# A change to a kernel

A Trainium2 kernel in Tile for eight cores. Each change is traced through the code before it is run; then its result is given, and at the end why.

## The inputs

From the reference program:

~~~python
kernel_name = 'mk_sandwich_d1_jaxref_r4_7a4c79'
_drawn_inputs = setup_float32
def setup_float32(seed: int=0):
    np.random.seed(seed)
    _w = jnp.asarray
    def _L0_attn_setup():
        import jax, jax.numpy as jnp
        import numpy as np
        B, N, D = (8, 256, 256)
        H = 16
        HD = D // H
        key = jax.random.key(0)
        ks = jax.random.split(key, 5)
        s = 0.02
        return {'x': jax.random.normal(ks[0], (B, N, D), dtype=jnp.float32), 'w_attn': jax.random.normal(ks[1], (D, 3 * D), dtype=jnp.float32) * s, 'b_attn': jnp.zeros((3 * D,), dtype=jnp.float32), 'w_proj': jax.random.normal(ks[2], (D, D), dtype=jnp.float32) * s, 'b_proj': jnp.zeros((D,), dtype=jnp.float32)}
    _L0_attn_in = _L0_attn_setup()
    def _L0_ffn_setup():
        import jax, jax.numpy as jnp
        import numpy as np
        D_IN, D_HID = (256, 1024)
        def _ternary(key, shape):
            return jax.random.randint(key, shape, -1, 2).astype(jnp.float32)
        def _tlin(x, w, s):
            return jnp.einsum('bsi,oi->bso', x, w) * s
        key = jax.random.key(0)
        ks = jax.random.split(key, 12)
        inv = lambda fan: 1.0 / np.sqrt(fan).astype(np.float32)
        return {'x': jax.random.normal(ks[0], (4, 512, D_IN), dtype=jnp.float32), 'w1_w': _ternary(ks[1], (D_HID, D_IN)), 'w1_s': jax.random.uniform(ks[2], (D_HID,), dtype=jnp.float32) * inv(D_IN), 'w2_w': _ternary(ks[3], (D_HID, D_IN)), 'w2_s': jax.random.uniform(ks[4], (D_HID,), dtype=jnp.float32) * inv(D_IN), 'h1_w': _ternary(ks[5], (D_HID, D_HID)), 'h1_s': jax.random.uniform(ks[6], (D_HID,), dtype=jnp.float32) * inv(D_HID), 'h2_w': _ternary(ks[7], (D_HID, D_HID)), 'h2_s': jax.random.uniform(ks[8], (D_HID,), dtype=jnp.float32) * inv(D_HID), 'w3_w': _ternary(ks[9], (D_IN, D_HID)), 'w3_s': jax.random.uniform(ks[10], (D_IN,), dtype=jnp.float32) * inv(D_HID)}
    _L0_ffn_in = _L0_ffn_setup()
    _d = {'L0_attn_x': _L0_attn_in['x'], 'L0_attn_w_attn': _L0_attn_in['w_attn'], 'L0_attn_b_attn': _L0_attn_in['b_attn'], 'L0_attn_w_proj': _L0_attn_in['w_proj'], 'L0_attn_b_proj': _L0_attn_in['b_proj'], 'L0_ffn_w1_w': _L0_ffn_in['w1_w'], 'L0_ffn_w1_s': _L0_ffn_in['w1_s'], 'L0_ffn_w2_w': _L0_ffn_in['w2_w'], 'L0_ffn_w2_s': _L0_ffn_in['w2_s'], 'L0_ffn_h1_w': _L0_ffn_in['h1_w'], 'L0_ffn_h1_s': _L0_ffn_in['h1_s'], 'L0_ffn_h2_w': _L0_ffn_in['h2_w'], 'L0_ffn_h2_s': _L0_ffn_in['h2_s'], 'L0_ffn_w3_w': _L0_ffn_in['w3_w'], 'L0_ffn_w3_s': _L0_ffn_in['w3_s']}
    _x0 = _d['L0_attn_x']
    _d['L0_attn_x'] = jax.random.normal(jax.random.fold_in(jax.random.key(0), 1), (1, 4096, 256), dtype=_x0.dtype)
    del _x0
    return _d
def setup_float32(seed=0):
    import zlib
    import numpy as np
    out = dict(_drawn_inputs(seed))
    spreads = {'L0_attn_b_attn': (0.0, 0.1), 'L0_attn_b_proj': (0.0, 0.1)}
    factors = {}
    for name, (base, spread) in spreads.items():
        noise = np.random.default_rng([zlib.crc32(name.encode()), seed]).standard_normal(out[name].shape)
        drawn = base * np.exp(spread * noise) if base else spread * noise
        out[name] = jnp.asarray(drawn.astype(out[name].dtype))
    for name, factor in factors.items():
        out[name] = (out[name] * factor).astype(out[name].dtype)
    return out
def setup_inputs():
    return {k: jnp.asarray(v).astype(jnp.bfloat16) for k, v in setup_float32(0).items()}
~~~

## The kernel

This version passes the check below.

~~~python
import numpy as np
import ml_dtypes
from contextlib import ExitStack
import concourse.bass as bass
from concourse import mybir
BF = mybir.dt.bfloat16
F32 = mybir.dt.float32
ACT = mybir.ActivationFunctionType
ALU = mybir.AluOpType
ENG = mybir.EngineType
CORES = ("core_a", "core_b", "hbm")
GROUPS = [list(range(8))]
D = 256
EPS = 1e-5
CHUNKS = [(0, 256), (256, 384), (384, 512)]
BUDGET = 2048
SAFE_SCORE = 60.0
SAFE_ROW = (SAFE_SCORE * 4.0 / 257.0) ** 2 / 16.0
END = "end"
HOLD = "hold"
LOCK = "lock"
def input_shard_spec():
    return {
        "L0_ffn_w1_w": (CORES, None),
        "L0_ffn_w2_w": (CORES, None),
        "L0_ffn_h1_w": (CORES, None),
        "L0_ffn_h2_w": (CORES, None),
        "L0_ffn_w3_w": (None, CORES),
        "L0_ffn_w1_s": (CORES,),
        "L0_ffn_w2_s": (CORES,),
        "L0_ffn_h1_s": (CORES,),
        "L0_ffn_h2_s": (CORES,),
    }
def _masks():
    k = np.arange(128)[:, None]
    jj = np.arange(16)[None, :]
    return np.stack([(k <= 8 * jj + r) for r in range(8)]).astype(ml_dtypes.bfloat16)
def _slack():
    return (8 * np.arange(128)[:, None] + 7 - np.arange(1032)[None, :]).astype(np.float32)
PACKED = (0,)
def _stream():
    out, cur, fill = [], [], 0
    for ci, (c0, c1) in enumerate(CHUNKS):
        d0, d1 = c0 // 16, c1 // 16
        kbs = [0] + list(range(max(d0, 1), d1)) + list(range(1, d0))
        total = sum(c1 - max(c0, 16 * kb) for kb in kbs)
        cap = 512 if ci in PACKED else -(-total // (-(-total // 512) * 16)) * 16
        for Q in range(4):
            if cur and ci not in PACKED:
                out.append((cur, fill))
                cur, fill = [], 0
            for kb in kbs:
                lo = max(c0, 16 * kb)
                if kb == 0 and cur and fill + c1 - c0 > cap:
                    out.append((cur, fill))
                    cur, fill = [], 0
                while lo < c1:
                    n = min(c1 - lo, cap - fill)
                    cur.append((ci, Q, kb, lo, n, fill, kb == 0 and lo == c0, kb == kbs[-1], kb == kbs[-1] and lo + n == c1))
                    fill += n
                    lo += n
                    if fill == cap:
                        out.append((cur, fill))
                        cur, fill = [], 0
    if cur:
        out.append((cur, fill))
    return out
def kernel(tc, ins, outs):
    nc = tc.nc
    x = ins["L0_attn_x"]
    out = outs[0]
    pid = nc.sync.partition_id()
    iddram = nc.inline_tensor(np.eye(128).astype(ml_dtypes.bfloat16), name="kident")
    mdram = nc.inline_tensor(_masks(), name="kmasks")
    bdram = nc.inline_tensor(np.kron(np.eye(8), np.ones((16, 16))).astype(ml_dtypes.bfloat16), name="kblk")
    fdram = nc.inline_tensor(_slack(), name="kslack")
    with ExitStack() as es:
        P1 = es.enter_context(tc.tile_pool(name="persist", bufs=1))
        PW = es.enter_context(tc.tile_pool(name="work", bufs=3))
        PP = es.enter_context(tc.tile_pool(name="probs", bufs=6))
        OP = es.enter_context(tc.tile_pool(name="psO", bufs=1, space=bass.MemoryType.PSUM))
        MP = es.enter_context(tc.tile_pool(name="psM", bufs=1, space=bass.MemoryType.PSUM))
        eS = ExitStack()
        SP = eS.enter_context(tc.tile_pool(name="psS", bufs=3, space=bass.MemoryType.PSUM))
        e0 = ExitStack()
        P0 = e0.enter_context(tc.tile_pool(name="early", bufs=1))
        def st(nm="s"):
            return SP.tile([128, 2, 512], F32, tag="s", name=nm)
        def mt(nm):
            return MP.tile([128, 512], F32, tag="m", name=nm)[:]
        def ot():
            return OP.tile([128, 512], F32, tag="po", name="po")
        xkv = P0.tile([128, 4, D], BF, name="xkv")
        nc.sync.dma_start(out=xkv[:], in_=x[0].rearrange("(c t p) d -> c p t d", c=8, p=128)[bass.ds(pid, 1)].rearrange("o p t d -> (o p) t d"))
        xq = P1.tile([128, 4, D], BF, name="xq")
        nc.sync.dma_start(out=xq[:], in_=x[0].rearrange("(t p r) d -> r p t d", r=8, p=128)[bass.ds(pid, 1)].rearrange("o p t d -> (o p) t d"))
        dmask = P1.tile([128, 16], BF, name="dmask")
        nc.sync.dma_start(out=dmask[:], in_=mdram[bass.ds(pid, 1)].rearrange("o p f -> (o p) f"))
        wa = P0.tile([128, 2, 768], BF, name="wa")
        nc.scalar.dma_start(out=wa[:], in_=ins["L0_attn_w_attn"][:, :].rearrange("(c p) f -> p c f", p=128))
        ba = P0.tile([1, 768], BF, name="ba")
        nc.scalar.dma_start(out=ba[:], in_=ins["L0_attn_b_attn"][:].unsqueeze(0))
        ident = P1.tile([128, 128], BF, name="ident")
        nc.scalar.dma_start(out=ident[:], in_=iddram[:, :])
        blk = P0.tile([128, 128], BF, name="blk")
        nc.scalar.dma_start(out=blk[:], in_=bdram[:, :])
        wraw = P0.tile([128, 2816], BF, name="wraw")
        nc.sync.dma_start(out=wraw[:, 0:256], in_=ins["L0_ffn_w1_w"][:, :])
        nc.sync.dma_start(out=wraw[:, 256:512], in_=ins["L0_ffn_w2_w"][:, :])
        nc.sync.dma_start(out=wraw[:, 512:1536], in_=ins["L0_ffn_h1_w"][:, :])
        nc.sync.dma_start(out=wraw[:, 1536:2560], in_=ins["L0_ffn_h2_w"][:, :])
        nc.sync.dma_start(out=wraw[:, 2560:2816].rearrange("p (a i) -> p a i", a=2), in_=ins["L0_ffn_w3_w"][:, :].rearrange("(a p) i -> p a i", p=128))
        wp = P1.tile([128, 4, D], BF, name="wp")
        scol = P0.tile([128, 6], BF, name="scol")
        scf = P0.tile([128, 6], F32, name="scf")
        diag = P0.tile([128, 6, 128], BF, name="diag")
        vaug = [P1.tile([128, 32, 8, 32], BF, name=f"vaug{o}") for o in range(2)]
        qT = P1.tile([128, 4, 512], BF, name="qT")
        kown = P0.tile([128, 4, 512], BF, name="kown")
        vown = P0.tile([128, 2, 4, 128], BF, name="vown")
        wown = P0.tile([128, 2816], BF, name="wown")
        kall = P1.tile([128, 4, 8, 512], BF, name="kall")
        vall = [P0.tile([128, 8, 512], BF, name=f"vall{o}") for o in range(2)]
        wall = P1.tile([128, 8, 2816], BF, name="wall")
        two_ones = float(np.array([0x3F803F80], np.uint32).view(np.float32)[0])
        ALL = slice(0, 128)
        def ln_stats(src_list, parts=None):
            n = len(src_list)
            parts = parts or [ALL] * n
            r = parts[0] if n == 1 else ALL
            st6 = PW.tile([128, n, 6], F32, tag="st6", name="st6")
            mv = PW.tile([128, n, 2], F32, tag="mv", name="mv")
            if any(p != r for p in parts):
                nc.vector.memset(mv[:], 1.0)
            for i, s in enumerate(src_list):
                nc.vector.bn_stats(st6[parts[i], i, :], s)
            for i, s in enumerate(src_list):
                nc.vector.bn_aggr(mv[parts[i], i, :], st6[parts[i], i, :])
            ve = PW.tile([128, n], F32, tag="ve", name="ve")
            nc.vector.tensor_scalar(ve[r], mv[r, :, 1], EPS, None, ALU.add)
            rs = PW.tile([128, n], F32, tag="rs", name="rs")
            nc.gpsimd.tensor_tensor(rs[r], ve[r], mhalf[r, 0:n], op=ALU.pow)
            return mv, rs
        def normalize(dst, src, mv, rs, t, eng=None, r=ALL):
            (eng or nc.vector).tensor_scalar(dst, src, mv[r, t, 0:1], rs[r, t:t + 1], ALU.subtract, ALU.mult)
        mhalf = P1.tile([128, 8], F32, name="mhalf")
        mxq = P1.tile([128, 2], F32, name="mxq")
        ones = P1.tile([1, 128], BF, name="ones")
        warm = P1.tile([128, 128], BF, name="warm")
        wqk = P0.tile([128, 2, 2, 16, 32], BF, name="wqk")
        brow = P0.tile([1, 2, 16, 32], BF, name="brow")
        bcol = P0.tile([128, 2, 4], F32, name="bcol")
        onec = P0.tile([128, 1], BF, name="onec")
        bq4 = P0.tile([128, 4], F32, name="bq4")
        flag = P0.tile([1, 1], mybir.dt.int32, name="flag")
        xT = {}
        def spin(n, late=False):
            if n == 0:
                return
            pw = ot()[:] if late else mt("spin")
            for _ in range(n):
                nc.tensor.matmul(pw[:, 0:128], lhsT=warm[:], rhs=warm[:], start=True, stop=True)
        xnt = {}
        def norm(nm, src, mv, rs):
            xnt[nm] = []
            for t in range(4):
                xn = PW.tile([128, D], BF, tag="xn", name="xn", bufs=4)
                normalize(xn[:], src[:, t, :], mv, rs, t)
                xnt[nm].append(xn)
        def trans(nm, h, eng):
            if h == 0:
                xT[nm] = P0.tile([128, 2, 512], BF, name="xT_" + nm)
            ps = st()
            pt = ps[:].rearrange("p a b -> p (a b)").bitcast(BF)
            for i in range(2):
                for c in range(2):
                    nc.tensor.transpose(pt[:, 256 * i + 128 * c:256 * i + 128 * c + 128], xnt[nm][2 * h + i][:, 128 * c:128 * c + 128], ident[:])
            o_ = xT[nm][:, :, 256 * h:256 * h + 256].rearrange("p c (i f) -> p i c f", i=2)
            i_ = pt[:, 0:512].rearrange("p (i c f) -> p i c f", i=2, c=2)
            if eng == "s":
                nc.scalar.copy(o_, i_)
            else:
                nc.vector.tensor_copy(o_, i_)
        def qk(which, nm, Q, dst, eng):
            ps = st()
            for h in range(2):
                for c in range(2):
                    nc.tensor.matmul(ps[:, 0, 256 * h:256 * h + 256], lhsT=wqk[:, which, c, 4 * Q:4 * Q + 4, :].rearrange("p h d -> p (h d)"), rhs=xT[nm][:, c, 256 * h:256 * h + 256], start=(c == 0), stop=(c == 1))
            b = bcol[:, which, Q:Q + 1]
            if which == 0 and eng == "v":
                nc.vector.tensor_scalar(dst, ps[:, 0, :], b, 0.25, ALU.add, ALU.mult)
            elif which == 0:
                nc.scalar.activation(dst, ps[:, 0, :], ACT.Identity, bias=bq4[:, Q:Q + 1], scale=0.25)
            elif eng == "v":
                nc.vector.tensor_scalar(dst, ps[:, 0, :], b, None, ALU.add)
            else:
                nc.scalar.activation(dst, ps[:, 0, :], ACT.Identity, bias=b)
        def vproj(tt):
            ps = st()
            for i in range(2):
                t = 2 * tt + i
                for c in range(2):
                    nc.tensor.matmul(ps[:, i, 0:256], lhsT=xT["kv"][:, c, 128 * t:128 * t + 128], rhs=wa[:, c, 512:768], start=(c == 0), stop=(c == 1))
            (nc.vector.tensor_copy if tt else nc.scalar.copy)(vown[:, :, 2 * tt:2 * tt + 2, :].rearrange("p o t f -> p t o f"), ps[:, :, 0:256].rearrange("p t (o f) -> p t o f", o=2))
        with tc.manual_schedule(engines={ENG.PE, ENG.Activation, ENG.DVE, ENG.Pool}):
            nc.vector.memset(warm[:], 0.0)
            nc.vector.memset(ones[:], 1.0)
            nc.vector.memset(mhalf[:], -0.5)
            nc.vector.memset(onec[:], 1.0)
            nc.vector.memset(brow[:], 0.0)
            nc.vector.memset(brow[:, 1, :, 16:17], 1.0)
            nc.gpsimd.memset(wqk[:], 0.0)
            for o in range(2):
                nc.gpsimd.memset(vaug[o][:].rearrange("p k h d -> p (k h) d")[:, :, 16:32].bitcast(F32), two_ones)
            spin(38)
            nc.scalar.copy(brow[:, :, :, 0:16], ba[:, 0:512].rearrange("p (t h d) -> p t h d", t=2, d=16))
            for c in range(2):
                nc.scalar.copy(wqk[:, :, c, :, 0:16], wa[:, c, 0:512].rearrange("p (t h d) -> p t h d", t=2, d=16))
            pg = ot()[:].rearrange("p (a b) -> p a b", a=2)
            for which in range(2):
                for o in range(2):
                    f0 = 256 * which + 128 * o
                    dst = pg[:, which, 128 * o:128 * o + 128]
                    for c in range(2):
                        nc.tensor.matmul(dst, lhsT=wa[:, c, f0:f0 + 128], rhs=wa[:, c, f0:f0 + 128], start=(c == 0), stop=False)
                    nc.tensor.matmul(dst, lhsT=ba[:, f0:f0 + 128], rhs=ba[:, f0:f0 + 128], start=False, stop=True)
            pb = st()
            for which in range(2):
                for Q in range(4):
                    nc.tensor.matmul(pb[:, 0, 4 * which + Q:4 * which + Q + 1], lhsT=brow[:, which, 4 * Q:4 * Q + 4, :].rearrange("p h d -> p (h d)"), rhs=ones[:, 0:1], start=True, stop=True)
            nc.scalar.copy(bcol[:].rearrange("p w q -> p (w q)"), pb[:, 0, 0:8])
            nc.scalar.mul(bq4[:], pb[:, 0, 0:4], 0.25)
            spin(18)
            mvk, rsk = ln_stats([xkv[:, t, :] for t in range(4)])
            mvq, rsq = ln_stats([xq[:, t, :] for t in range(4)])
            norm("kv", xkv, mvk, rsk)
            trans("kv", 0, "s")
            spin(6)
            trans("kv", 1, "s")
            spin(9)
            norm("q", xq, mvq, rsq)
            qk(1, "kv", 0, kown[:, 0, :], "s")
            gq = P0.tile([128, 256], F32, name="gq")
            nc.vector.tensor_tensor(gq[:].rearrange("p (o f) -> p o f", o=2), pg[:, 0, 0:256].rearrange("p (o f) -> p o f", o=2), blk[:].unsqueeze(1).broadcast_to([128, 2, 128]), op=ALU.mult)
            gg = P0.tile([128, 256], F32, name="gg")
            nc.vector.tensor_tensor(gg[:], gq[:], pg[:, 1, 0:256], op=ALU.mult)
            gr = P0.tile([128, 2], F32, name="gr")
            nc.vector.tensor_reduce(gr[:], gg[:].rearrange("p (o f) -> p o f", o=2), axis=mybir.AxisListType.X, op=ALU.add)
            okf = P0.tile([128, 2], BF, name="okf")
            nc.vector.tensor_scalar(okf[:], gr[:], SAFE_ROW, None, ALU.is_le)
            trans("q", 0, "s")
            vproj(0)
            trans("q", 1, "v")
            vproj(1)
            pf = st()
            for o in range(2):
                nc.tensor.matmul(pf[0:1, 0, 0:1], lhsT=okf[:, o:o + 1], rhs=onec[:], start=(o == 0), stop=(o == 1))
            nc.vector.tensor_copy(flag[:], pf[0:1, 0, 0:1])
            qk(0, "q", 0, qT[:, 0, :], "v")
            qk(1, "kv", 1, kown[:, 1, :], "v")
            qk(0, "q", 1, qT[:, 1, :], "s")
            qk(1, "kv", 2, kown[:, 2, :], "v")
            qk(0, "q", 2, qT[:, 2, :], "s")
            last_t = CHUNKS[-1][0] // 128
            nc.vector.tensor_copy(mxq[:, 0:1], mvq[:, last_t, 0:1])
            nc.vector.tensor_scalar(mxq[:, 1:2], mvq[:, last_t, 1:2], EPS, None, ALU.add)
            nsafe = nc.values_load(flag[0:1, 0:1], min_val=0, max_val=256)
            qk(1, "kv", 3, kown[:, 3, :], "v")
            qk(0, "q", 3, qT[:, 3, :], "s")
        order = [("k", 0), ("v", 0), ("k", 1), ("k", 2), ("v", 1), ("k", 3)]
        with tc.collective(replica_groups=GROUPS, shared_outs=[kall[:]] + [t[:] for t in vall], sems=6) as cc:
            for i, (nm, a) in enumerate(order):
                dst = kall[:, a] if nm == "k" else vall[a][:]
                src = kown[:, a, :] if nm == "k" else vown[:, a, :, :].rearrange("p a f -> p (a f)")
                cc.remote_dma_broadcast_einops(dst, src, remote_sem=cc.sems[i], repeat="R p f -> S p R f")
            for i, (nm, a) in enumerate(order):
                cc.wait_inc(cc.sems[i], 16, acquire=[kall[:, a] if nm == "k" else vall[a][:]])
        with tc.If(nsafe < 256, preferred_fallthrough_block=False):
            slack = wqk[:].rearrange("p a c h d -> p (a c h d)").bitcast(F32)
            pen = wown[:, 0:2048].bitcast(F32)
            sm = xT["kv"][:].rearrange("p c f -> p (c f)").bitcast(F32)
            mneg = xT["q"][:, 0, 0:128]
            mx = PW.tile([128, 8], F32, tag="mx", name="mx", bufs=1)
            mm1 = PW.tile([128, 1], F32, tag="mm1", name="mm1", bufs=1)
            rowm = PW.tile([128, 4], F32, tag="rowm", name="rowm", bufs=1)
            nc.vector.memset(rowm[:], 0.0)
            for p in range(4):
                nc.vector.memset(rowm[32 * p:32 * p + 32, p:p + 1], 1.0)
            qz = [xT["q"][:, 1, 128 * p:128 * p + 128] for p in range(4)]
            tcol = PW.tile([128, 4], F32, tag="tcol", name="tcol", bufs=1)
            nc.sync.dma_start(out=slack, in_=fdram[:, bass.ds(7 - pid, 1024)])
            for t in range(4):
                nc.vector.memset(tcol[:, t:t + 1], 1024.0 * t)
            nc.vector.memset(mneg, 0.0)
            qv = qT[:].rearrange("p q (t f) -> p (q t) f", t=4)
            with tc.For_i(0, 4, 1) as Q:
                with tc.For_i(0, 4, 1) as t:
                    qd = qv[:, bass.ds(4 * Q + t, 1), :].rearrange("p o f -> p (o f)")
                    for p in range(4):
                        nc.vector.tensor_scalar(qz[p], qd, rowm[:, p:p + 1], None, ALU.mult)
                    for g in range(4):
                        nc.vector.tensor_scalar(pen, slack, tcol[:, bass.ds(t, 1)], -1024.0 * g, ALU.add, ALU.add)
                        nc.vector.tensor_scalar(pen, pen, 0.0, 1e30, ALU.min, ALU.mult)
                        for p in range(4):
                            ps = st()
                            for i in range(2):
                                nc.tensor.matmul(ps[:, i, :], lhsT=qz[p], rhs=kall[:, bass.ds(Q, 1), 2 * g + i, :].rearrange("p o f -> p (o f)"), start=True, stop=True)
                            for i in range(2):
                                nc.vector.tensor_tensor(sm, ps[:, i, :], pen[:, 512 * i:512 * i + 512], op=ALU.add)
                                nc.vector.tensor_reduce(mx[:, 4 + i:5 + i], sm, axis=mybir.AxisListType.X, op=ALU.max)
                            if g == 0:
                                nc.vector.tensor_tensor(mx[:, p:p + 1], mx[:, 4:5], mx[:, 5:6], op=ALU.max)
                            else:
                                nc.vector.tensor_tensor(mx[:, 6:7], mx[:, 4:5], mx[:, 5:6], op=ALU.max)
                                nc.vector.tensor_tensor(mx[:, p:p + 1], mx[:, p:p + 1], mx[:, 6:7], op=ALU.max)
                    for p in range(4):
                        nc.vector.tensor_scalar(mneg[:, 32 * p + 16:32 * p + 17], mx[:, p:p + 1], -1.0, None, ALU.mult)
                    ps = st()
                    pt = ps[:].rearrange("p a b -> p (a b)").bitcast(BF)
                    nc.tensor.transpose(pt[:, 0:128], mneg, ident[:])
                    nc.vector.tensor_tensor(qd, qd, pt[:, 0:128], op=ALU.add)
        nc.gpsimd.memset(wp[:], 0.0)
        for p in range(4):
            nc.sync.dma_start(out=wp[32 * p:32 * p + 16, :, :], in_=ins["L0_attn_w_proj"][:, :].rearrange("(q p d) f -> p d q f", p=4, d=16)[p])
        nc.sync.dma_start(out=wp[16:17, 0, :], in_=ins["L0_attn_b_proj"][:].unsqueeze(0))
        bv = P0.tile([128, 4], BF, name="bv")
        nc.gpsimd.memset(bv[:], 0.0)
        for p in range(4):
            nc.sync.dma_start(out=bv[32 * p:32 * p + 16, :], in_=ins["L0_attn_b_attn"][512:768].rearrange("(q p d) -> p d q", p=4, d=16)[p], allow_slow_non_contiguous=True)
        nc.sync.dma_start(out=bv[16:17, 0:1], in_=onec[0:1, 0:1])
        brow2 = brow[:, 0].rearrange("p h d -> p (h d)").rearrange("p (i f) -> p i f", i=2)
        for i, nm in enumerate(["w1_s", "w2_s", "h1_s", "h2_s"]):
            nc.sync.dma_start(out=scol[:, i:i + 1], in_=ins["L0_ffn_" + nm][:].unsqueeze(1), allow_slow_non_contiguous=True)
        nc.sync.dma_start(out=scol[:, 4:6], in_=ins["L0_ffn_w3_s"][:].rearrange("(a p) -> p a", p=128), allow_slow_non_contiguous=True)
        def vcopy(o, r0, r1):
            nc.vector.tensor_copy(vaug[o][:, 4 * r0:4 * r1, :, 0:16], vall[o][:, r0:r1, :].rearrange("p r (t h d) -> p (r t) h d", h=8, d=16))
        def setup():
            nc.vector.tensor_copy(scf[:], scol[:])
            nc.vector.tensor_scalar(scf[:, 1:2], scf[:, 1:2], 0.5, None, ALU.mult)
            for i in range(6):
                nc.vector.tensor_scalar(diag[:, i, :], ident[:], scf[:, i:i + 1], None, ALU.mult)
            kind = [0] * 2 + [1] * 2 + [2] * 8 + [3] * 8 + [4, 5]
            for g in range(0, 22, 4):
                n = min(4, 22 - g)
                pt = mt("wt")
                for i in range(g, g + n):
                    nc.tensor.matmul(pt[:, 128 * (i - g):128 * (i - g) + 128], lhsT=wraw[:, 128 * i:128 * i + 128], rhs=diag[:, kind[i], :], start=True, stop=True)
                nc.vector.tensor_copy(wown[:, 128 * g:128 * g + 128 * n], pt[:, 0:128 * n])
                yield END
            for r in range(0, 4, 2):
                vcopy(1, r, r + 2)
                yield END
            for o in range(2):
                for r in (4, 6):
                    vcopy(o, r, r + 2)
                    yield END
            for c in range(2):
                h = slice(128 * c, 128 * c + 128)
                ps = mt("bp")
                for Q in range(4):
                    nc.tensor.matmul(ps[0:1, 0:128], lhsT=bv[:, Q:Q + 1], rhs=wp[:, Q, h], start=(Q == 0), stop=(Q == 3))
                nc.vector.tensor_copy(brow2[:, 0, h], ps[0:1, 0:128])
                nc.vector.tensor_tensor(brow2[:, 1, h], ps[0:1, 0:128], brow2[:, 0, h], op=ALU.subtract)
                if c == 0:
                    yield END
            for i in range(2):
                nc.sync.dma_start(out=wp[16 + i:17 + i, 0, :], in_=brow2[:, i, :])
        shuf = [16 + (i % 16) for i in range(32)]
        rows = [[(t, slice(max(c0, 128 * t) - 128 * t, min(c1, 128 * t + 128) - 128 * t)) for t in range(c0 // 128, -(-c1 // 128))] for c0, c1 in CHUNKS]
        x1s = [P1.tile([128, len(a), D], F32, name=f"x1_{i}") for i, a in enumerate(rows)]
        aT = [P1.tile([128, 4, c1 - c0], BF, name=f"aT{i}") for i, (c0, c1) in enumerate(CHUNKS)]
        ofins = [P1.tile([128, len(a), D], BF, name=f"ofin{i}") for i, a in enumerate(rows)]
        class Tl:
            pass
        def make_tiles():
            ts = []
            for pieces, w in _stream():
                for pp in range(2):
                    t = Tl()
                    t.pieces, t.w, t.pp = pieces, w, pp
                    ts.append(t)
            return ts
        po_of = {}
        later = []
        def emit_S(t):
            t.s = st()
            for (_, Q, kb, lo, n, off, *_) in t.pieces:
                for i in range(2):
                    p = 2 * t.pp + i
                    nc.tensor.matmul(
                        t.s[:, i, off:off + n],
                        lhsT=kall[32 * p:32 * p + 32, Q, kb // 4, 128 * (kb % 4):128 * (kb % 4) + 128],
                        rhs=qT[32 * p:32 * p + 32, Q, lo:lo + n],
                        start=True, stop=True, tile_position=(32 * p, 0))
        def emit_E(t):
            t.pr = PP.tile([128, 2, 512], BF, tag="pr", name="pr")
            nc.scalar.activation(t.pr[:, :, 0:t.w], t.s[:, :, 0:t.w], ACT.Exp)
            for (_, _, kb, lo, n, off, *_) in t.pieces:
                a, b = max(lo, 16 * kb), min(lo + n, 16 * kb + 16)
                if a < b:
                    v = t.pr[:, :, off + a - lo:off + b - lo]
                    nc.vector.tensor_tensor(v, v, dmask[:, a - 16 * kb:b - 16 * kb].unsqueeze(1).broadcast_to([128, 2, b - a]), op=ALU.mult)
        def finish_heads(ci, Q):
            w = CHUNKS[ci][1] - CHUNKS[ci][0]
            end = ci == len(CHUNKS) - 1 and Q == 3
            po = po_of[ci, Q]
            oc = po
            if not end:
                oc = PW.tile([128, 256], F32, tag="oc", name="oc", bufs=2)
                nc.vector.tensor_copy(oc[:, 0:w], po[:, 0:w])
            rb = PW.tile([128, 256], F32, tag="rb", name="rb", bufs=2)
            nc.vector.stream_shuffle(rb[:, 0:w], oc[:, 0:w], shuf)
            def scale(a, b):
                nc.vector.reciprocal(rb[:, a:b], rb[:, a:b])
                nc.vector.tensor_tensor(aT[ci][:, Q, a:b], oc[:, a:b], rb[:, a:b], op=ALU.mult)
            if end:
                scale(0, w)
            else:
                later.extend(lambda a=a: scale(a, min(a + 128, w)) for a in range(0, w, 128))
        def emit_PV(ta, t, pieces):
            for k, (ci, Q, kb, lo, n, off, first, kend, done_) in enumerate(pieces):
                c0 = CHUNKS[ci][0]
                if first:
                    po_of[ci, Q] = ot()
                for p in range(4):
                    nc.tensor.matmul(
                        po_of[ci, Q][32 * p:32 * p + 32, lo - c0:lo - c0 + n],
                        lhsT=vaug[Q // 2][:, kb, 4 * (Q % 2) + p, :],
                        rhs=(ta, t)[p // 2].pr[:, p % 2, off:off + n],
                        start=first, stop=done_, tile_position=(0, 32 * p))
                if done_:
                    finish_heads(ci, Q)
                    if Q == 3 and ci < len(CHUNKS) - 1:
                        queue.append([ci, ffn(ci, False), 0])
                    return pieces[k + 1:]
            return []
        def ffn(ci, last):
            c0, c1 = CHUNKS[ci]
            w = c1 - c0
            nt = len(rows[ci])
            x1, ofin = x1s[ci], ofins[ci]
            pr = [r for _, r in rows[ci]]
            xqr = [xq[r, t, :] for t, r in rows[ci]]
            cl = [slice(128 * t + r.start - c0, 128 * t + r.stop - c0) for t, r in rows[ci]]
            def bank(nm):
                return tb(nm, last) if last or tail else mt(nm)
            def mm(dst, lhsT, rhs, k, n, pos=None):
                nc.tensor.matmul(dst, lhsT=lhsT, rhs=rhs, start=(k == 0), stop=(k == n - 1), **({"tile_position": (0, pos)} if pos is not None else {}))
            def rowmm(dst, t, lhsT, rhs, k, n):
                mm(dst[pr[t], 256 * t:256 * t + 256], lhsT, rhs, k, n, None if pr[t] == ALL else pr[t].start)
            def copy_rows(dst, src, eng):
                full = [t for t in range(nt) if pr[t] == ALL]
                if full:
                    eng(dst[:, 0:len(full), :], src[:, 0:256 * len(full)].rearrange("p (t f) -> p t f", t=len(full)))
                for t in range(nt):
                    if pr[t] != ALL:
                        eng(dst[pr[t], t, :], src[pr[t], 256 * t:256 * t + 256])
            ysb = None if last else PL.tile([128, nt, D], F32, tag=f"z{ci}", name="ysb", bufs=1)
            if not last:
                for _ in range(nt + 1):
                    yield -2
            if not last:
                yield LOCK
            py = bank("py")
            for t in range(nt):
                for Q in range(4):
                    if last and Q == 3:
                        yield -4
                    yield 256
                    rowmm(py, t, aT[ci][:, Q, cl[t]], wp[:, Q, :], Q, 4)
            if last:
                ysb = py[:, 0:256 * nt].rearrange("p (t f) -> p t f", t=nt)
            else:
                copy_rows(ysb, py, nc.vector.tensor_copy)
                yield END
            mv, rs = ln_stats([ysb[pr[t], t, :] for t in range(nt)], pr)
            yield -6 if last else -2
            eng = nc.vector if last else nc.gpsimd
            for t in range(nt):
                yn = PW.tile([128, D], F32, tag="ynl" if last else "yn", name="yn", bufs=1 if last else 2)
                r = pr[t]
                if last:
                    sm = PW.tile([128, 4], F32, tag="smal", name="sm", bufs=1)
                    nc.vector.scalar_tensor_tensor(yn[r], ysb[r, t, :], mv[r, t, 0:1], xqr[t], ALU.subtract, ALU.mult, accum_out=sm[r, 0:1])
                    nc.vector.tensor_scalar(sm[r, 1:2], sm[r, 0:1], 2.0 / D, None, ALU.mult)
                    nc.vector.tensor_scalar(yn[r], ysb[r, t, :], mv[r, t, 0:1], None, ALU.subtract)
                    nc.vector.scalar_tensor_tensor(sm[r, 2:3], mv[r, t, 1:2], rs[r, t:t + 1], sm[r, 1:2], ALU.mult, ALU.add)
                    nc.vector.scalar_tensor_tensor(sm[r, 3:4], sm[r, 2:3], rs[r, t:t + 1], mxq[r, 1:2], ALU.mult, ALU.add)
                    nc.vector.tensor_scalar(sm[r, 3:4], sm[r, 3:4], EPS, None, ALU.max)
                    rs2 = PW.tile([128, 1], F32, tag="rs2", name="rs2", bufs=1)
                    nc.gpsimd.tensor_tensor(rs2[r], sm[r, 3:4], mhalf[r, 0:1], op=ALU.pow)
                    nc.vector.scalar_tensor_tensor(x1[r, t, :], yn[r], rs[r, t:t + 1], xqr[t], ALU.mult, ALU.add)
                else:
                    normalize(yn[r], ysb[r, t, :], mv, rs, t, eng, r)
                    eng.tensor_tensor(x1[r, t, :], yn[r], xqr[t], op=ALU.add)
            for _ in range(0 if last else nt):
                yield -2
            if last:
                mv, rs = mxq[:].unsqueeze(1), rs2
            else:
                mv, rs = ln_stats([x1[pr[t], t, :] for t in range(nt)], pr)
            yield -7 if last else -2
            x2T = PL.tile([128, 2, w], BF, name=f"x2T{ci}")
            xns = []
            for t in range(nt):
                xn = PW.tile([128, D], BF, tag="xn", name="xn", bufs=4)
                normalize(xn[pr[t]], x1[pr[t], t, :], mv, rs, t, eng, pr[t])
                xns.append(xn)
            if last:
                calm.append(True)
            if not last:
                yield -2
                yield -3
            if not last:
                yield LOCK
            pt = bank("pt").bitcast(BF)
            for t in range(nt):
                for c in range(2):
                    yield 128
                    nc.tensor.transpose(pt[:, w * c + cl[t].start:w * c + cl[t].stop], xns[t][pr[t], 128 * c:128 * c + 128], ident[pr[t], pr[t]])
            nc.vector.tensor_copy(x2T[:], pt[:, 0:2 * w].rearrange("p (c f) -> p c f", c=2))
            yield -1 if last else END
            if last:
                hts = [PP.tile([128, 8, w], BF, tag="pr", name=f"hl{i}") for i in range(3)]
            else:
                hts = [PL.tile([128, 8, w], BF, tag=f"h{ci}", bufs=3, name=f"h{ci}_{i}") for i in range(2)]
            h0 = hts[1]
            G = 256 // w
            if last:
                for R0 in range(0, 8, G):
                    pu = [bank("pu"), bank("pv")]
                    for i in range(2):
                        for r in range(G):
                            for c in range(2):
                                yield w
                                mm(pu[i][:, r * w:r * w + w], wall[:, R0 + r, 256 * i + 128 * c:256 * i + 128 * c + 128], x2T[:, c, :], c, 2)
                    u, u2 = [a[:, 0:G * w].rearrange("p (r f) -> p r f", r=G) for a in pu]
                    g = PW.tile([128, G, w], F32, tag="gg", name="g", bufs=2)
                    nc.scalar.activation(g[:], u, ACT.Tanh, scale=0.5)
                    v = PW.tile([128, G, w], BF, tag="vv", name="v", bufs=3)
                    nc.scalar.copy(v[:], u2)
                    gb = PW.tile([128, G, w], BF, tag="gb", name="gb", bufs=3)
                    nc.vector.scalar_tensor_tensor(gb[:], g[:], 1.0, u, ALU.add, ALU.mult)
                    if R0:
                        nc.vector.tensor_tensor(h0[:, R0 - G:R0, :], prev[0][:], prev[1][:], op=ALU.mult)
                    prev = (gb, v)
                nc.vector.tensor_tensor(h0[:, 8 - G:8, :], prev[0][:], prev[1][:], op=ALU.mult)
                yield -4
            else:
                g = hts[0]
                rpb = min(4, 512 // w)
                nr = rpb // 2
                pre = PL.tile([128, 8, 2, w], BF, name=f"pre{ci}")
                def tanh(R):
                    nc.scalar.activation(g[:, R:R + 2 * nr, :], pre[:, R:R + 2 * nr, 0, :], ACT.Tanh, scale=0.5)
                def gate(R):
                    v = slice(R, R + 2 * nr)
                    nc.vector.scalar_tensor_tensor(pre[:, v, 0, :], g[:, v, :], 1.0, pre[:, v, 0, :], ALU.add, ALU.mult)
                    nc.vector.tensor_tensor(h0[:, v, :], pre[:, v, 0, :], pre[:, v, 1, :], op=ALU.mult)
                for R0 in range(0, 8, nr):
                    if R0 >= 3 * nr and R0 // nr % 2:
                        tanh(R0 - 3 * nr)
                    if R0 >= 4 * nr and R0 // nr % 2 == 0:
                        gate(R0 - 4 * nr)
                    yield LOCK
                    pu = bank("pu")
                    for r in range(nr):
                        for i in range(2):
                            o = (2 * r + i) * w
                            for c in range(2):
                                yield w
                                mm(pu[:, o:o + w], wall[:, R0 + r, 256 * i + 128 * c:256 * i + 128 * c + 128], x2T[:, c, :], c, 2)
                    nc.vector.tensor_copy(pre[:, R0:R0 + nr, :, :].rearrange("p r i f -> p (r i f)"), pu[:, 0:2 * nr * w])
                    yield END
                gate(8 - 4 * nr)
                yield -2
                tanh(8 - 2 * nr)
                yield -2
                gate(8 - 2 * nr)
                yield -2
            src = h0
            for li in range(2):
                if last:
                    dst = hts[2 - 2 * li]
                    for R0 in range(0, 8, G):
                        ph = bank("ph")
                        for R in range(R0, R0 + G):
                            for k in range(8):
                                b = 512 + 1024 * li + 128 * k
                                yield w
                                mm(ph[:, w * (R - R0):w * (R - R0) + w], wall[:, R, b:b + 128], src[:, k, :], k, 8)
                        nc.scalar.activation(dst[:, R0:R0 + G, :], ph[:, 0:G * w].rearrange("p (r f) -> p r f", r=G), ACT.Gelu)
                        yield END
                else:
                    dst = PL.tile([128, 8, w], BF, tag=f"h{ci}", bufs=3, name=f"h{li + 1}_{ci}")
                    prh = pre[:].rearrange("p r i f -> p (r i f)").rearrange("p (l r f) -> p l r f", l=2, r=8)[:, li]
                    kept = 0
                    for R0 in range(0, 8, rpb):
                        yield LOCK
                        ph = bank("ph")
                        for r in range(rpb):
                            R = R0 + r
                            for k in range(8):
                                b = 512 + 1024 * li + 128 * k
                                yield w
                                mm(ph[:, r * w:r * w + w], wall[:, R, b:b + 128], src[:, k, :], k, 8)
                        if tail:
                            if kept:
                                nc.scalar.activation(dst[:, 0:kept], prh[:, 0:kept], ACT.Gelu)
                                kept = 0
                            nc.scalar.activation(dst[:, R0:R0 + rpb, :], ph[:, 0:rpb * w].rearrange("p (r f) -> p r f", r=rpb), ACT.Gelu)
                        else:
                            nc.vector.tensor_copy(prh[:, R0:R0 + rpb, :], ph[:, 0:rpb * w].rearrange("p (r f) -> p r f", r=rpb))
                            kept = R0 + rpb
                        yield END
                    if (ci, li) == (0, 1) and kept:
                        held.append((dst, prh))
                        while held:
                            yield HOLD
                    else:
                        both = len(held)
                        for d, p in held:
                            nc.scalar.activation(d[:], p, ACT.Gelu)
                        held.clear()
                        if kept:
                            nc.scalar.activation(dst[:], prh, ACT.Gelu)
                        yield -20 if both else -12 if kept else -7
                src = dst
            z = None if last else PL.tile([128, nt, D], F32, tag=f"z{ci}", name="z", bufs=1)
            if not last:
                yield LOCK
            pz = bank("pz") if last else mt("pz")
            for t in range(nt):
                for k in range(8):
                    yield 256
                    rowmm(pz, t, src[:, k, cl[t]], wall[:, k, 2560:2816], k, 8)
            if last:
                z = pz[:, 0:256 * nt].rearrange("p (t f) -> p t f", t=nt)
            else:
                copy_rows(z, pz, nc.scalar.copy if tail else nc.vector.tensor_copy)
                yield END
            mv, rs = ln_stats([z[pr[t], t, :] for t in range(nt)], pr)
            for t in range(nt):
                if not last:
                    yield -1
                while near and not calm and not last:
                    yield HOLD
                zn = PW.tile([128, D], F32, tag="ynl" if last else "yn", name="zn", bufs=1 if last else 2)
                r = pr[t]
                if last:
                    nc.vector.tensor_scalar(zn[r], z[r, t, :], mv[r, t, 0:1], None, ALU.subtract)
                    nc.vector.scalar_tensor_tensor(ofin[r, t, :], zn[r], rs[r, t:t + 1], x1[r, t, :], ALU.mult, ALU.add)
                else:
                    normalize(zn[r], z[r, t, :], mv, rs, t, eng, r)
                    eng.tensor_tensor(ofin[r, t, :], zn[r], x1[r, t, :], op=ALU.add)
            yield END
        def gather(ci):
            oall = PL.tile([128, 8, len(rows[ci]), D], BF, name=f"oall{ci}")
            if ci == len(CHUNKS) - 1:
                ((t, r),) = rows[ci]
                parts = [(a, a + 32, 0, 1) for a in range(r.start, r.stop, 32)]
            elif any(r != ALL for _, r in rows[ci]):
                parts = [(r.start, r.stop, i, i + 1) for i, (t, r) in enumerate(rows[ci])]
            else:
                parts = [(0, 128, 0, len(rows[ci]))]
            with tc.collective(replica_groups=GROUPS, shared_outs=[oall[min(p[0] for p in parts):max(p[1] for p in parts)]], sems=len(parts)) as cc:
                for i, (a, b, u, v) in enumerate(parts):
                    cc.remote_dma_broadcast_einops(oall[a:b, :, u:v, :].rearrange("p r t d -> p r (t d)"), ofins[ci][a:b, u:v, :].rearrange("p t d -> p (t d)"), remote_sem=cc.sems[i], repeat="R p f -> S p R f")
                for i, (a, b, u, v) in enumerate(parts):
                    cc.wait_inc(cc.sems[i], 16, acquire=[oall[a:b, :, u:v, :]])
            for i, (a, b, u, v) in enumerate(parts):
                for t in range(u, v):
                    (nc.scalar if i % 2 else nc.sync).dma_start(out=out[0].rearrange("(t p r) d -> t p r d", p=128, r=8)[rows[ci][t][0], a:b], in_=oall[a:b, :, t, :])
        tail = []
        turn = [0, 0]
        def tb(nm, last):
            turn[last] += 1
            return TP.tile([128, 512], F32, tag=f"t{(1 + turn[1]) % 6 if last else turn[0] % 2}", name=nm)[:]
        held = []
        calm = []
        near = []
        owner = [None]
        tiles = make_tiles()
        n = len(tiles)
        queue = [[None, setup(), 0]]
        done = []
        def advance(e, budget, pe):
            while True:
                if e[2] is LOCK:
                    if not pe:
                        return "blocked", budget
                    if owner[0] is not None:
                        return HOLD, budget
                    owner[0] = e
                    e[2] = 0
                elif e[2]:
                    if not pe:
                        return "blocked", budget
                    if budget < e[2]:
                        return "spent", budget
                    budget -= e[2]
                    e[2] = 0
                try:
                    r = next(e[1])
                except StopIteration:
                    done.append(e[0])
                    queue.remove(e)
                    return "done", budget
                if r is LOCK:
                    e[2] = LOCK
                    continue
                if r is END or r is HOLD:
                    if r is END and owner[0] is e:
                        owner[0] = None
                    return r, budget
                if r <= 0:
                    return -r, budget
                e[2] = r
        def keep_clock(n):
            if n:
                sp = mt("hold")
                for _ in range(n):
                    nc.tensor.matmul(sp, lhsT=warm[:], rhs=wall[:, 0, 0:512], start=True, stop=True)
        def run_bg(budget):
            pe, idle = True, 0
            for e in sorted(queue, key=lambda e: e is not owner[0]):
                r, budget = advance(e, budget, pe)
                if r in ("end", "spent"):
                    pe = False
                elif r == HOLD:
                    idle = max(idle, 2)
                elif r not in ("done", "blocked"):
                    idle = max(idle, r)
            if owner[0] is None and (pe or idle >= 7):
                keep_clock(min(idle, int(budget) // 512 if idle < 7 else idle + 3))
        def step(j):
            if j >= n - 6:
                near.append(True)
            emit_E(tiles[j])
            emit_E(tiles[j + 1])
            if j == 0:
                vcopy(0, 0, 2)
                vcopy(0, 2, 4)
            for f in later[:1]:
                f()
            del later[:1]
            if j + 2 < n:
                emit_S(tiles[j + 2])
                emit_S(tiles[j + 3])
            rest = []
            if j >= 2:
                rest = emit_PV(tiles[j - 2], tiles[j - 1], tiles[j - 1].pieces)
            if 4 <= j < n - 2:
                run_bg(BUDGET if j < n - 4 else BUDGET // 2)
            if rest:
                emit_PV(tiles[j - 2], tiles[j - 1], rest)
        MANUAL = {ENG.PE, ENG.Activation, ENG.DVE}
        j = 0
        with tc.manual_schedule(engines=MANUAL):
            emit_S(tiles[0])
            emit_S(tiles[1])
            while queue:
                step(j)
                j += 2
        with tc.collective(replica_groups=GROUPS, shared_outs=[wall[:]], sems=1) as cc:
            cc.remote_dma_broadcast_einops(wall[:], wown[:], remote_sem=cc.sems[0], repeat="R p f -> S p R f")
            cc.wait_inc(cc.sems[0], 16, acquire=[wall[:]])
        e0.close()
        PL = es.enter_context(tc.tile_pool(name="late", bufs=1, reuse_waits="tile"))
        with tc.manual_schedule(engines=MANUAL | {ENG.Pool}):
            while j < n:
                step(j)
                j += 2
            emit_PV(tiles[n - 2], tiles[n - 1], tiles[n - 1].pieces)
            eS.close()
            TP = es.enter_context(tc.tile_pool(name="psT", bufs=1, space=bass.MemoryType.PSUM, reuse_waits="tile"))
            tail.append(True)
            fill = list(queue)
            e = [len(CHUNKS) - 1, ffn(len(CHUNKS) - 1, True), 0]
            queue.append(e)
            while e in queue:
                r, _ = advance(e, 1e9, True)
                if r == "done":
                    break
                n512 = 0 if r == "end" else r
                left = 512 * n512
                pe = n512 > 0
                for f in fill:
                    while f in queue:
                        k, left = advance(f, left, pe)
                        if k != "end" or left < 512:
                            break
                spin(int(left) // 128, True)
            while queue:
                run_bg(1e9)
        for ci in range(len(CHUNKS)):
            gather(ci)
~~~

## The check

Each version is built for the chip and then run in the instruction-level simulator with its race detector on. The run must end, and the outputs must be finite and agree with the reference within bounds. A version can fail by a data race, a semaphore race, a deadlock, NaN or inf, wrong values, a read of memory that it has not written, or a refusal by the build. The simulator fills memory that was never written with NaN and refuses most reads of bytes that still belong to an earlier tile. Tile gives a tile its slot at its first write; tiles of one tag take their slots in the order in which the code first writes them, while other ready work may be reordered; a deadlock over slots is found when the kernel is built.

## Change 1, to the kernel above

~~~diff
--- before.py
+++ after.py
@@ -37,7 +37,7 @@
     return np.stack([(k <= 8 * jj + r) for r in range(8)]).astype(ml_dtypes.bfloat16)
 def _slack():
     return (8 * np.arange(128)[:, None] + 7 - np.arange(1032)[None, :]).astype(np.float32)
-PACKED = (0,)
+PACKED = (0,2)
 def _stream():
     out, cur, fill = [], [], 0
     for ci, (c0, c1) in enumerate(CHUNKS):
@@ -675,7 +675,7 @@
         turn = [0, 0]
         def tb(nm, last):
             turn[last] += 1
-            return TP.tile([128, 512], F32, tag=f"t{(1 + turn[1]) % 6 if last else turn[0] % 2}", name=nm)[:]
+            return TP.tile([128, 512], F32, tag=f"t{2 + turn[1] % 4 if last else turn[0] % 2}", name=nm)[:]
         held = []
         calm = []
         near = []
~~~

### Trace

1. The diff.
 - Hunk 1: `PACKED = (0,2)`. Chunk 2 (384, 512) gets `cap = 512` and loses its flush at each `Q`. This changes `pieces`, `w`, tile count `n`, the score banks `t.s`, `pr`, `po`, and where `near` and the tail begin.
 - Hunk 2: the last chunk's `tb` tags change from `t{(1+turn[1])%6}` to `t{2+turn[1]%4}`. The others keep t0/t1. This touches the PSUM pool `psT`.

2. The stream by hand. Chunk 0 totals 2176 columns per Q: Q0 leaves fill 128, Q1 256, Q2 384. At Q3, 384+256>512 flushes, and Q3 leaves 128. That gives 18 tiles, as before; chunk 1 still flushes the 128.
 Chunk 1 totals 128+576+1920=2624, cap 448, 6 tiles per Q, and Q3 leaves 2624-2240=384.
 Chunk 2 no longer flushes that remainder. Its kb 0 needs 384+128=512, not above 512, so it joins chunk 1's last tile and fills it exactly.
 Chunk 2 totals 128+576+2944=3648 per Q. Q0 has 3520 left: 6×512+448. At Q1, 448+128>512 flushes. Q1 leaves 64, Q2 128, Q3 192. That is 7+7+7+7+1=29 tiles against 32. The stream falls from 74 to 71 and `n` from 148 to 142, still even.

3. Does a tile mixing chunks 1 and 2 index wrongly? `emit_S` uses absolute `lo:lo + n`; `emit_E` masks per piece with `16 * kb`; `emit_PV` takes `c0 = CHUNKS[ci][0]` per piece. All offsets are multiples of 16 and at most 512, so each score output stays in one bank, and columns 0 to `t.w` are all written before Exp. Closed.

4. Could a group start on part of its columns? `start=first` clears the bank's bits over its quadrants (the Trainium skill's PSUM page), so kb 0 must cover all 128 columns at once. The flush `fill + c1 - c0 > cap` keeps kb 0 whole: offsets 384, 0, 64, 128. Later kbs add within those columns. Each (ci, Q) has its own `ot()`, so groups do not share an open bank.

5. The mixed tile in `emit_PV`: the done piece of (1,3) calls `finish_heads(1,3)`, appends `ffn(1)` and returns the kb 0 piece of (2,0) as `rest`. `run_bg` follows, then `emit_PV(..., rest)` takes `ot()`. The single `po` slot is freed by the `tensor_copy` to `oc` that `finish_heads` has already emitted. Could `rest` be lost? Its second return value is dropped, but it contains no `done_`. The later mid-tile ends, (2,1) and (2,2), also lie before `n - 2`, with seven tiles of Q3 following (2,2).

6. Is `aT[1][:, 3]` read before its scale? `ffn(1)` yields -2 twice (nt=1); the closure in `later` is emitted at the next step, before the first read. Each Q spans at least six steps and adds one closure, so there is no backlog, and `oc`/`rb` with two buffers suffice. The last (2,3) scales directly, before the tail.

7. Three fewer background steps leave more of `ffn(0)` and `ffn(1)` for the tail. Could `held` or `near` spin for ever? Everything up to `ffn(1)`'s start is unchanged. `ffn(0)` has some 23 steps of 2048 by then, so it is far ahead, and `ffn(1)` clears `held` at the end of a later layer. `calm` is appended by `ffn(2, True)`, which takes no LOCK. If `tail` turns true mid-layer, `kept` is flushed first.

8. Slots while three generators overlap: `mv`/`rs` have three buffers and each generator holds at most one; `xn` has four and the demand is 2+1+1. Both fit.

9. Tail banks. `last` turns: py t3, pt t4, pu/pv t5,t2 then t3,t4, t5,t2, t3,t4; ph t5,t2,t3,t4 twice; pz t5. Is t3 still read as `ysb` at turn 5? Its last read is the write of `x1`, emitted before `x2T`. Turn 7 reuses t5 after Tanh and the `gb` operation, both emitted. Reuse always follows emitted readers, so no cycle arises.
 Non-last banks t0/t1 rotate under LOCK, one owner at a time. A half-filled t0 held across a yield can no longer be requested by `last`; the sets are disjoint. Space: 6 tags × 1 bank, plus `po` and `m`, make 8 banks, after `eS.close()` frees 6.

10. Tail `hl` tiles use tag "pr" with 8×128=1024 elements, the same size as 2×512, after every PV is emitted. The setup phase ends inside chunk 0 (about step 30, before chunk 0's end near 36), unaffected.

11. Weighing: no fault found. The riskiest new access is (2,0)'s kb 0 sharing the tile of (1,3); it closes by `return pieces[k + 1:]` and the later `emit_PV` of `rest`. The residual risk is an unforeseen slot wait from the altered tail interleaving. The forecast is a pass.

Verdict before the run: it passes the check (chance of passing: 88 in 100).

### Result

The version passed the check.

## Why change 1 passed

A near version deadlocked:

~~~text
concourse.bass_interp.DeadlockException: Deadlock detected!
Tile pu_4834 (needed by I-4836, InstMatmult from kernel.py::448) is waiting for a slot of tag 't0' of pool 'psT' (bufs=1); all of that tag's slots are held by ph_4796.
If the tiles on a line above must be live at the same time, raise bufs= for their tag or give some of them another tag.
Core 0, ins I-4837, InstMatmult from kernel.py::448 deadlocked waiting for instruction I-4836, InstMatmult from kernel.py::448 to start in instruction I-4837
Core 0, ins I-4838, InstMatmult from kernel.py::448 deadlocked waiting for instruction I-4837, InstMatmult from kernel.py::448 to start in instruction I-4838
[cut]
~~~

From that version to this one:

~~~diff
--- before.py
+++ after.py
@@ -676,5 +676,5 @@
         def tb(nm, last):
             turn[last] += 1
-            return TP.tile([128, 512], F32, tag=f"t{(1 + turn[1]) % 6 if last else turn[0] % 2}", name=nm)[:]
+            return TP.tile([128, 512], F32, tag=f"t{2 + turn[1] % 4 if last else turn[0] % 2}", name=nm)[:]
         held = []
         calm = []
~~~

The fragile place is the PSUM rotation of the tail. Packing chunk 2 cuts the stream from 74 to 71 entries, so three fewer background steps leave more of `ffn(1, False)` for the tail. There it shares PE with `ffn(2, True)`.

`fill` advances the older generator on a limited `left`. With chunk 1's `w=128`, one `ph` bank needs 32 matmuls of 128, a budget of 4096, so `spent` can leave it half written while the LOCK stays held.

Under `(1 + turn[1]) % 6`, the last chunk's fifth bank is the second `pu` and takes t0, one of the tags that `turn[0] % 2` also gives out. From the start of the gating loop to its `yield -4` only positive yields occur. `advance` with 1e9 consumes those without returning to `fill`.

The near message fits: `pu_4834` waits for t0, held by `ph_4796`. In the tail branch the Gelu that evacuates a `ph` bank is emitted straight after its last matmul, before the next yield, so a `ph` that still holds t0 was paused mid-fill. Its remaining matmuls and its Gelu are then emitted after that `pu` matmul, and PE is manually scheduled.

`2 + turn[1] % 4` keeps the last chunk on t2 to t5, disjoint from t0 and t1. Each reuse then follows readers already emitted. The rule comes from the code and the message. That the old tags passed before presumably rested on where `ffn(1)` stood then, which no run printed here shows.

On a chip. No chip run of this version is shown, and a pass in the simulator leaves that open.

The trace in hindsight. The forecast was right. Step 9 decided it: "A half-filled t0 held across a yield can no longer be requested by `last`" is the near version's fault, though step 11 ranked the mixed tile as riskier.

Step 6 is false in "Each Q spans at least six steps and adds one closure": chunk 0 has about four entries per Q and adds two closures, since w is 256. One closure per step still clears them.

Step 4 overstates in "so kb 0 must cover all 128 columns at once": by the same PSUM page, columns whose bits `start` has cleared are overwritten by the next matmul without the flag, so a split kb 0 would also begin clean. The flush keeps kb 0 whole in any case.

Step 9 is false in "Its last read is the write of `x1`": that line reads `yn`, `rs` and `xqr`. The last read of `ysb` is the earlier `tensor_scalar` subtracting `mv`. It is still emitted before the reuse.

The counts 71 and 142 and the bank sequence recount correctly. The pass settles the residual slot doubt of step 11 for the checker.

To carry over. When a change shifts how far interleaved generators have come, check that no bank tag of one can be requested while another, paused mid-fill, still holds it and its remaining instructions come later in a manually ordered engine.
